# A change to a kernel

A Trainium2 kernel in Tile. Each change is traced through the code before it is run; then its result is given, and at the end why.

## The reference

~~~python
import numpy as np
import jax
import jax.numpy as jnp
def _softmax(x, axis=-1):
    return jax.nn.softmax(x, axis=axis)
def _gelu(x):
    return jax.nn.gelu(x, approximate=True)
def _silu(x):
    return jax.nn.silu(x)
def _sigmoid(x):
    return jax.nn.sigmoid(x)
def _layernorm(x, axis=-1, eps=1e-05):
    m = jnp.mean(x, axis=axis, keepdims=True)
    v = jnp.var(x, axis=axis, keepdims=True)
    return (x - m) / jnp.sqrt(v + eps)
def _scatter_add(tgt, idx, src, axis=0):
    return tgt.at[idx].add(src)
def _segment_sum(src, seg, n):
    return jax.ops.segment_sum(src, seg, n)
kernel_name = 'mk_prb_d1_jaxref_r4_9d34b8'
def setup_inputs(seed: int=0):
    np.random.seed(seed)
    _w = jnp.asarray
    def _L0_attn_setup():
        import jax, jax.numpy as jnp
        import numpy as np
        B, L, C, H, W = (4, 1024, 256, 16, 128)
        D = C // H
        STRIDE = W // 2
        def _local_attention(x, w_qkv, b_qkv, w_out, b_out):
            b, l, c = x.shape
            pad = -l % W
            x = jnp.pad(x, ((0, 0), (0, pad), (0, 0)))
            lp = l + pad
            qkv = (x @ w_qkv + b_qkv).reshape(b, lp, 3, H, D).transpose(2, 0, 3, 1, 4)
            q, k, v = (qkv[0], qkv[1], qkv[2])
            nw = (lp - W) // STRIDE + 1
            idx = jnp.arange(nw)[:, None] * STRIDE + jnp.arange(W)[None, :]
            qw = q[:, :, idx, :]
            kw = k[:, :, idx, :]
            vw = v[:, :, idx, :]
            scores = jnp.einsum('bhnqd,bhnkd->bhnqk', qw, kw) / jnp.sqrt(jnp.float32(D))
            probs = jax.nn.softmax(scores, axis=-1)
            ow = jnp.einsum('bhnqk,bhnkd->bhnqd', probs, vw)
            o = ow.transpose(0, 2, 3, 1, 4).reshape(b, nw * W, c)
            o = o @ w_out + b_out
            return o[:, :l, :]
        key = jax.random.key(seed)
        k0, k1, k2 = jax.random.split(key, 3)
        s = 0.02
        return {'x': jax.random.normal(k0, (B, L, C), jnp.float32), 'w_qkv': jax.random.normal(k1, (C, 3 * C), jnp.float32) * s, 'b_qkv': jnp.zeros((3 * C,), jnp.float32), 'w_out': jax.random.normal(k2, (C, C), jnp.float32) * s, 'b_out': jnp.zeros((C,), jnp.float32)}
    _L0_attn_in = _L0_attn_setup()
    def _L0_ffn_setup():
        import jax, jax.numpy as jnp
        import numpy as np
        TOP_K = 2
        key = jax.random.key(seed)
        k1, k2, k3, k4 = jax.random.split(key, 4)
        B, T, D, H, E = (2, 512, 256, 512, 8)
        x = jax.random.normal(k1, (B, T, D), dtype=jnp.float32)
        w12 = jax.random.normal(k2, (E, 2 * H, D), dtype=jnp.float32) * D ** (-0.5)
        w3 = jax.random.normal(k3, (E, D, H), dtype=jnp.float32) * H ** (-0.5)
        gate_w = jax.random.normal(k4, (E, D), dtype=jnp.float32) * D ** (-0.5)
        return {'x': x, 'w12': w12, 'w3': w3, 'gate_w': gate_w}
    _L0_ffn_in = _L0_ffn_setup()
    _d = {'L0_attn_x': _L0_attn_in['x'], 'L0_attn_w_qkv': _L0_attn_in['w_qkv'], 'L0_attn_b_qkv': _L0_attn_in['b_qkv'], 'L0_attn_w_out': _L0_attn_in['w_out'], 'L0_attn_b_out': _L0_attn_in['b_out'], 'L0_ffn_w12': _L0_ffn_in['w12'], 'L0_ffn_w3': _L0_ffn_in['w3'], 'L0_ffn_gate_w': _L0_ffn_in['gate_w']}
    _x0 = _d['L0_attn_x']
    _d['L0_attn_x'] = jax.random.normal(jax.random.fold_in(jax.random.key(seed), 1), (8, 512, 256), dtype=_x0.dtype)
    del _x0
    return _d
def reference(L0_attn_x, L0_attn_w_qkv, L0_attn_b_qkv, L0_attn_w_out, L0_attn_b_out, L0_ffn_w12, L0_ffn_w3, L0_ffn_gate_w):
    def _L0_attn_ref(x, w_qkv, b_qkv, w_out, b_out):
        import jax, jax.numpy as jnp
        import numpy as np
        B, L, C, H, W = (4, 1024, 256, 16, 128)
        D = C // H
        STRIDE = W // 2
        def _local_attention(x, w_qkv, b_qkv, w_out, b_out):
            b, l, c = x.shape
            pad = -l % W
            x = jnp.pad(x, ((0, 0), (0, pad), (0, 0)))
            lp = l + pad
            qkv = (x @ w_qkv + b_qkv).reshape(b, lp, 3, H, D).transpose(2, 0, 3, 1, 4)
            q, k, v = (qkv[0], qkv[1], qkv[2])
            nw = (lp - W) // STRIDE + 1
            idx = jnp.arange(nw)[:, None] * STRIDE + jnp.arange(W)[None, :]
            qw = q[:, :, idx, :]
            kw = k[:, :, idx, :]
            vw = v[:, :, idx, :]
            scores = jnp.einsum('bhnqd,bhnkd->bhnqk', qw, kw) / jnp.sqrt(jnp.float32(D))
            probs = jax.nn.softmax(scores, axis=-1)
            ow = jnp.einsum('bhnqk,bhnkd->bhnqd', probs, vw)
            o = ow.transpose(0, 2, 3, 1, 4).reshape(b, nw * W, c)
            o = o @ w_out + b_out
            return o[:, :l, :]
        return _local_attention(x, w_qkv, b_qkv, w_out, b_out)
    def _L0_ffn_ref(x, w12, w3, gate_w):
        import jax, jax.numpy as jnp
        import numpy as np
        TOP_K = 2
        E = gate_w.shape[0]
        H = w3.shape[-1]
        scores = jnp.einsum('btd,ed->bte', x, gate_w)
        topk_scores, topk_idx = jax.lax.top_k(scores, TOP_K)
        topk_probs = jax.nn.softmax(topk_scores, axis=-1)
        total_probs = jnp.sum(jax.nn.one_hot(topk_idx, E, dtype=topk_probs.dtype) * topk_probs[..., None], axis=-2)
        h12 = jnp.einsum('btd,ehd->bteh', x, w12)
        h1, h2 = (h12[..., :H], h12[..., H:])
        hidden = jax.nn.silu(h1) * h2
        expert_out = jnp.einsum('bteh,edh->bted', hidden, w3)
        y = jnp.sum(total_probs[..., None] * expert_out, axis=-2)
        return y
    x = L0_attn_x
    xn = _layernorm(x, axis=-1)
    x = x + _L0_attn_ref(xn, L0_attn_w_qkv, L0_attn_b_qkv, L0_attn_w_out, L0_attn_b_out) + _L0_ffn_ref(xn, L0_ffn_w12, L0_ffn_w3, L0_ffn_gate_w)
    return x
_drawn_inputs = setup_inputs
def setup_inputs(seed=0):
    import zlib
    import numpy as np
    out = dict(_drawn_inputs(seed))
    spreads = {'L0_attn_b_qkv': (0.0, 0.285), 'L0_attn_b_out': (0.0, 0.1)}
    factors = {'L0_attn_w_qkv': 7.014}
    for name, (base, spread) in spreads.items():
        noise = np.random.default_rng([zlib.crc32(name.encode()), seed]).standard_normal(out[name].shape)
        drawn = base * np.exp(spread * noise) if base else spread * noise
        out[name] = jnp.asarray(drawn.astype(out[name].dtype))
    for name, factor in factors.items():
        out[name] = (out[name] * factor).astype(out[name].dtype)
    return out
~~~

## The kernel

This version passes the check below.

~~~python
from contextlib import ExitStack
import concourse.bass as bass
import concourse.tile as tile
from concourse import mybir
from concourse.masks import make_identity
from concourse._compat import with_exitstack
F32 = mybir.dt.float32
AF = mybir.ActivationFunctionType
ALU = mybir.AluOpType
AX = mybir.AxisListType
PSUM = bass.MemoryType.PSUM
P = 128
B, L, C = 8, 512, 256
HEADS, D = 16, 16
W, STRIDE = 128, 64
NWIN = L // W
LQ = (NWIN - 1) * STRIDE + W
E, FF = 8, 512
KC = C // P
FC = FF // P
NT = L // P
HP = 32
NJ = P // HP
NG = HEADS // NJ
VW = 18
EPS = 1e-5
MASKED = -1e38
@with_exitstack
def tile_attn_moe_block(
    ctx: ExitStack,
    tc: tile.TileContext,
    x: bass.AP,
    w_qk: bass.AP,
    b_qk: bass.AP,
    w_v: bass.AP,
    b_v: bass.AP,
    w_out: bass.AP,
    b_out: bass.AP,
    w12t: bass.AP,
    w3t: bass.AP,
    gate_wt: bass.AP,
    out: bass.AP,
):
    nc = tc.nc
    const = ctx.enter_context(tc.tile_pool(name="const", bufs=1))
    res = ctx.enter_context(tc.tile_pool(name="res", bufs=1))
    wpool = ctx.enter_context(tc.tile_pool(name="w", bufs=2))
    lnp = ctx.enter_context(tc.tile_pool(name="ln", bufs=2))
    small = ctx.enter_context(tc.tile_pool(name="small", bufs=2))
    ffn = ctx.enter_context(tc.tile_pool(name="ffn", bufs=2))
    att = ctx.enter_context(tc.tile_pool(name="att", bufs=2))
    ps_h = ctx.enter_context(tc.tile_pool(name="ps_h", bufs=3, space=PSUM))
    ps_y = ctx.enter_context(tc.tile_pool(name="ps_y", bufs=2, space=PSUM))
    ps_s = ctx.enter_context(tc.tile_pool(name="ps_s", bufs=2, space=PSUM))
    ps_m = ctx.enter_context(tc.tile_pool(name="ps_m", bufs=1, space=PSUM))
    acc = [res.tile([P, NT, C], F32, tag=f"acc{b}", name=f"acc{b}") for b in range(B)]
    xnT = [res.tile([P, KC, L], F32, tag=f"xnT{b}", name=f"xnT{b}") for b in range(B)]
    prob = [res.tile([P, NT, E], F32, tag=f"prob{b}", name=f"prob{b}") for b in range(B)]
    def load_x(b):
        nc.sync.dma_start(out=acc[b], in_=x[b].rearrange("(t p) c -> p t c", p=P))
    def load_expert(e):
        w12 = wpool.tile([P, KC, 2 * FF], F32, tag="w12", name=f"w12_{e}")
        nc.sync.dma_start(out=w12, in_=w12t[e].rearrange("(k p) h -> p k h", p=P))
        w3 = wpool.tile([P, FC, C], F32, tag="w3", name=f"w3_{e}")
        nc.sync.dma_start(out=w3, in_=w3t[e].rearrange("(k p) c -> p k c", p=P))
        return w12, w3
    load_x(0)
    gw = const.tile([P, KC, E], F32, name="gw")
    nc.gpsimd.dma_start(out=gw, in_=gate_wt.rearrange("(k p) e -> p k e", p=P))
    experts = [load_expert(0)]
    load_x(1)
    wqk = const.tile([P, KC, 2, NG, P], F32, name="wqk")
    nc.gpsimd.dma_start(
        out=wqk, in_=w_qk.rearrange("(k p) s g m -> p k s g m", p=P)
    )
    wv = const.tile([P, KC, HEADS * VW], F32, name="wv")
    nc.gpsimd.dma_start(out=wv, in_=w_v.rearrange("(k p) m -> p k m", p=P))
    wo = const.tile([P, KC, C], F32, name="wo")
    nc.gpsimd.dma_start(out=wo, in_=w_out.rearrange("(k p) c -> p k c", p=P))
    bqk = const.tile([P, 2 * NG], F32, name="bqk")
    nc.gpsimd.dma_start(out=bqk, in_=b_qk)
    bv = const.tile([P, HEADS * VW], F32, name="bv")
    nc.gpsimd.dma_start(out=bv, in_=b_v.partition_broadcast(P))
    bo = const.tile([P, C], F32, name="bo")
    nc.gpsimd.dma_start(out=bo, in_=b_out.partition_broadcast(P))
    for b in range(2, B):
        load_x(b)
    ident = const.tile([P, P], F32, name="ident")
    make_identity(nc, ident)
    eps = const.tile([P, 1], F32, name="eps")
    nc.gpsimd.memset(eps, EPS)
    order = const.tile([P, E], F32, name="order")
    for e in range(E):
        nc.gpsimd.memset(order[:, e : e + 1], float(e - E))
    order_b = order.unsqueeze(1).to_broadcast([P, NT, E])
    mpads = []
    for i in range(2):
        mpad = const.tile([P, NG, P], F32, tag=f"mpad{i}", name=f"mpad{i}")
        nc.gpsimd.memset(mpad, 0.0)
        mpads.append(mpad)
    def over_e(t):
        return t.unsqueeze(2).to_broadcast([P, NT, E])
    def first_best(s, tag):
        m = small.tile([P, NT], F32, tag=f"m{tag}", name=f"m{tag}")
        nc.vector.tensor_reduce(m, s, AX.X, ALU.max)
        hit = small.tile([P, NT, E], F32, tag="hit", name="hit")
        nc.vector.tensor_tensor(hit, s, over_e(m), ALU.is_ge)
        nc.vector.tensor_tensor(hit, hit, order_b, ALU.mult)
        first = small.tile([P, NT], F32, tag="first", name="first")
        nc.vector.tensor_reduce(first, hit, AX.X, ALU.min)
        one = small.tile([P, NT, E], F32, tag=f"one{tag}", name=f"one{tag}")
        nc.vector.tensor_tensor(one, order_b, over_e(first), ALU.is_equal)
        return m, one
    def prologue(b):
        mv = small.tile([P, NT, 2], F32, tag="mv", name="mv")
        for t in range(NT):
            st = small.tile([P, 6], F32, tag="st", name="st")
            nc.vector.bn_stats(st, acc[b][:, t, :])
            nc.vector.bn_aggr(mv[:, t, :], st)
        rstd = small.tile([P, NT], F32, tag="rstd", name="rstd")
        nc.scalar.activation(rstd, mv[:, :, 1], AF.Sqrt, bias=eps)
        nc.vector.reciprocal(rstd, rstd)
        xn = lnp.tile([P, NT, C], F32, tag="xn", name="xn")
        for t in range(NT):
            nc.vector.tensor_scalar(
                xn[:, t, :],
                acc[b][:, t, :],
                mv[:, t, 0:1],
                rstd[:, t : t + 1],
                ALU.subtract,
                ALU.mult,
            )
        nc.gpsimd.tensor_tensor(
            acc[b], acc[b], bo.unsqueeze(1).to_broadcast([P, NT, C]), ALU.add
        )
        for k in range(KC):
            pt = ps_s.tile([P, L], F32, tag="s", name="pt")
            for t in range(NT):
                nc.tensor.transpose(
                    pt[:, t * P : (t + 1) * P], xn[:, t, k * P : (k + 1) * P], ident
                )
            nc.scalar.copy(xnT[b][:, k, :], pt)
        pg = ps_m.tile([P, 512], F32, tag="m", name="pg")
        for t in range(NT):
            for k in range(KC):
                nc.tensor.matmul(
                    pg[:, t * E : (t + 1) * E],
                    xnT[b][:, k, t * P : (t + 1) * P],
                    gw[:, k, :],
                    start=(k == 0),
                    stop=(k == KC - 1),
                )
        s = small.tile([P, NT, E], F32, tag="score", name="score")
        nc.vector.tensor_copy(s.rearrange("p t e -> p (t e)"), pg[:, : NT * E])
        m1, one1 = first_best(s, "a")
        rest = small.tile([P, NT, E], F32, tag="rest", name="rest")
        nc.vector.scalar_tensor_tensor(rest, one1, MASKED, s, ALU.mult, ALU.add)
        m2, one2 = first_best(rest, "b")
        p2 = small.tile([P, NT], F32, tag="p2", name="p2")
        nc.vector.tensor_tensor(p2, m2, m1, ALU.subtract)
        nc.scalar.activation(p2, p2, AF.Exp)
        p1 = small.tile([P, NT], F32, tag="p1", name="p1")
        nc.vector.tensor_scalar(p1, p2, 1.0, None, ALU.add)
        nc.vector.reciprocal(p1, p1)
        nc.vector.tensor_tensor(p2, p2, p1, ALU.mult)
        nc.vector.tensor_tensor(one1, one1, over_e(p1), ALU.mult)
        nc.vector.tensor_tensor(one2, one2, over_e(p2), ALU.mult)
        nc.vector.tensor_tensor(prob[b], one1, one2, ALU.add)
    def attention():
        for b in range(B):
            qT = att.tile([P, NG, LQ], F32, tag="qT", name=f"qT{b}")
            kT = att.tile([P, NG, LQ], F32, tag="kT", name=f"kT{b}")
            for g in range(NG):
                for side, dst in ((0, qT), (1, kT)):
                    pq = ps_m.tile([P, 512], F32, tag="m", name="pq")
                    for k in range(KC):
                        nc.tensor.matmul(
                            pq[:, :LQ],
                            wqk[:, k, side, g, :],
                            xnT[b][:, k, :LQ],
                            start=(k == 0),
                            stop=(k == KC - 1),
                        )
                    bias = bqk[:, side * NG + g : side * NG + g + 1]
                    if side == 0:
                        nc.vector.tensor_scalar(
                            dst[:, g, :], pq[:, :LQ], bias, D**-0.5, ALU.add, ALU.mult
                        )
                    else:
                        nc.scalar.activation(
                            dst[:, g, :], pq[:, :LQ], AF.Identity, bias=bias
                        )
                    yield
            for n in range(NWIN):
                yield from window(b, n, qT, kT)
    def window(b, n, qT, kT):
        w0 = n * STRIDE
        pv = ps_m.tile([P, 512], F32, tag="m", name="pval")
        for k in range(KC):
            nc.tensor.matmul(
                pv[:, : HEADS * VW],
                xnT[b][:, k, w0 : w0 + W],
                wv[:, k, :],
                start=(k == 0),
                stop=(k == KC - 1),
            )
        v = att.tile([P, HEADS, VW], F32, tag="v", name="v")
        nc.vector.tensor_tensor(
            v.rearrange("p h d -> p (h d)"), pv[:, : HEADS * VW], bv, ALU.add
        )
        yield
        mpad = mpads[n % 2]
        for j in range(NJ):
            rows = slice(j * HP, (j + 1) * HP)
            sc = ps_s.tile([P, NG, W], F32, tag="s", name="sc")
            for g in range(NG):
                nc.tensor.matmul(
                    sc[:, g, :],
                    qT[rows, g, w0 : w0 + W],
                    kT[rows, g, w0 : w0 + W],
                    start=True,
                    stop=True,
                )
            nc.vector.tensor_reduce(
                mpad[:, :, j * HP + D], sc, AX.X, ALU.max, negate=True
            )
            yield
        pm = ps_m.tile([P, 512], F32, tag="m", name="pm")
        for g in range(NG):
            nc.tensor.transpose(pm[:, g * P : (g + 1) * P], mpad[:, g, :], ident)
        qa = att.tile([P, NG, W], F32, tag="qa", name="qa")
        nc.vector.tensor_tensor(
            qa, pm.rearrange("p (g q) -> p g q", g=NG), qT[:, :, w0 : w0 + W], ALU.add
        )
        yield
        pr = att.tile([P, NJ, NG, W], F32, tag="pr", name="pr")
        for j in range(NJ):
            rows = slice(j * HP, (j + 1) * HP)
            st = ps_s.tile([P, NG, W], F32, tag="s", name="scT")
            for g in range(NG):
                nc.tensor.matmul(
                    st[:, g, :],
                    kT[rows, g, w0 : w0 + W],
                    qa[rows, g, :],
                    start=True,
                    stop=True,
                )
            nc.scalar.activation(pr[:, j, :, :], st, AF.Exp)
            yield
        po = ps_m.tile([P, 512], F32, tag="m", name="po")
        pw = po[:, : HEADS * VW].rearrange("p (h d) -> p h d", h=HEADS)
        for j in range(NJ):
            for g in range(NG):
                h = g * NJ + j
                nc.tensor.matmul(
                    pw[:, h, :], pr[:, j, g, :], v[:, h, :], start=True, stop=True
                )
        rden = att.tile([P, HEADS], F32, tag="rden", name="rden")
        nc.vector.reciprocal(rden, pw[:, :, D])
        o = att.tile([P, HEADS, D], F32, tag="o", name="o")
        nc.vector.tensor_tensor(
            o, pw[:, :, :D], rden.unsqueeze(2).to_broadcast([P, HEADS, D]), ALU.mult
        )
        yield
        pt = ps_m.tile([P, 512], F32, tag="m", name="pot")
        of = o.rearrange("p h d -> p (h d)")
        for k in range(KC):
            nc.tensor.transpose(
                pt[:, k * P : (k + 1) * P], of[:, k * P : (k + 1) * P], ident
            )
        oT = att.tile([P, KC, W], F32, tag="oT", name="oT")
        nc.scalar.copy(oT.rearrange("p k q -> p (k q)"), pt[:, : KC * W])
        yield
        pp = ps_m.tile([P, 512], F32, tag="m", name="pp")
        for k in range(KC):
            nc.tensor.matmul(
                pp[:, :C], oT[:, k, :], wo[:, k, :], start=(k == 0), stop=(k == KC - 1)
            )
        nc.vector.tensor_tensor(acc[b][:, n, :], pp[:, :C], acc[b][:, n, :], ALU.add)
        yield
    def hidden(w12, b, f, hid):
        ph = []
        for half in range(2):
            p = ps_h.tile([P, L], F32, tag="h", name=f"h{half + 1}")
            col = half * FF + f * P
            for k in range(KC):
                nc.tensor.matmul(
                    p,
                    w12[:, k, col : col + P],
                    xnT[b][:, k, :],
                    start=(k == 0),
                    stop=(k == KC - 1),
                )
            ph.append(p)
        s = ffn.tile([P, L], F32, tag="silu", name="silu", bufs=3)
        nc.scalar.activation(s, ph[0], AF.Silu)
        nc.vector.tensor_tensor(hid[:, f, :], ph[1], s, ALU.mult)
    def project(w3, e, b, t, hid):
        p = ps_y.tile([P, C], F32, tag="y", name="y")
        for f in range(FC):
            nc.tensor.matmul(
                p,
                hid[:, f, t * P : (t + 1) * P],
                w3[:, f, :],
                start=(f == 0),
                stop=(f == FC - 1),
            )
        nc.vector.scalar_tensor_tensor(
            acc[b][:, t, :],
            p,
            prob[b][:, t, e : e + 1],
            acc[b][:, t, :],
            ALU.mult,
            ALU.add,
        )
    def store(b):
        nc.sync.dma_start(out=out[b].rearrange("(t p) c -> p t c", p=P), in_=acc[b])
    prologue(0)
    prologue(1)
    stages = attention()
    units = [(e, b) for e in range(E) for b in range(B)]
    before = None
    for e, b in [*units, (None, None)]:
        if e is not None:
            if b == 0 and e + 1 < E:
                experts.append(load_expert(e + 1))
            hid = ffn.tile([P, FC, L], F32, tag="hid", name=f"hid_{e}_{b}")
            if e == 0 and b + 2 < B:
                prologue(b + 2)
        for i in range(FC):
            if e is not None:
                hidden(experts[e][0], b, i, hid)
                next(stages, None)
            if before is not None:
                pe, pb, phid = before
                project(experts[pe][1], pe, pb, i, phid)
                next(stages, None)
        if before is not None and before[0] == E - 1:
            store(before[1])
        before = (e, b, hid) if e is not None else None
    for _ in stages:
        raise AssertionError("attention must end among the experts")
def kernel(
    L0_attn_x,
    L0_attn_w_qkv,
    L0_attn_b_qkv,
    L0_attn_w_out,
    L0_attn_b_out,
    L0_ffn_w12,
    L0_ffn_w3,
    L0_ffn_gate_w,
):
    import numpy as np
    import concourse.bacc as bacc
    from concourse.bass_utils import run_bass_kernel_spmd
    w_qkv = np.asarray(L0_attn_w_qkv).reshape(C, 3, HEADS, D)
    b_qkv = np.asarray(L0_attn_b_qkv).reshape(3, HEADS, D)
    f32 = np.float32
    w_qk = np.zeros((C, 2, HEADS, HP), f32)
    w_qk[..., :D] = w_qkv[:, :2]
    b_qk = np.zeros((2, HEADS, HP), f32)
    b_qk[..., :D] = b_qkv[:2]
    b_qk[1, :, D] = 1.0
    w_v = np.zeros((C, HEADS, VW), f32)
    w_v[..., :D] = w_qkv[:, 2]
    b_v = np.zeros((HEADS, VW), f32)
    b_v[..., :D] = b_qkv[2]
    b_v[:, D] = 1.0
    ins = {
        "x": np.asarray(L0_attn_x),
        "w_qk": w_qk.reshape(C, 2, NG, P),
        "b_qk": b_qk.reshape(2 * NG, P).T,
        "w_v": w_v.reshape(C, HEADS * VW),
        "b_v": b_v.reshape(HEADS * VW),
        "w_out": np.asarray(L0_attn_w_out),
        "b_out": np.asarray(L0_attn_b_out),
        "w12t": np.asarray(L0_ffn_w12).transpose(0, 2, 1),
        "w3t": np.asarray(L0_ffn_w3).transpose(0, 2, 1),
        "gate_wt": np.asarray(L0_ffn_gate_w).T,
    }
    nc = bacc.Bacc("TRN2", target_bir_lowering=False, num_devices=1)
    arrays, args = {}, []
    for name, a in ins.items():
        a = np.ascontiguousarray(a)
        arrays[f"in_{name}"] = a
        args.append(
            nc.dram_tensor(
                f"in_{name}", a.shape, mybir.dt.from_np(a.dtype), kind="ExternalInput"
            ).ap()
        )
    args.append(nc.dram_tensor("out_0", (B, L, C), F32, kind="ExternalOutput").ap())
    with tile.TileContext(nc) as tc:
        tile_attn_moe_block(tc, *args)
    r = run_bass_kernel_spmd(nc, [arrays], core_ids=[0])
    return r.results[0]["out_0"]
~~~

## The check

Each version is built for the chip and then run in the instruction-level simulator with its race detector on. The run must end, and the outputs must be finite and agree with the reference within bounds. A version can fail by a data race, a semaphore race, a deadlock, NaN or inf, wrong values, a read of memory that it has not written, or a refusal by the build. The simulator fills memory that was never written with NaN and refuses most reads of bytes that still belong to an earlier tile. Tile gives a tile its slot at its first write; tiles of one tag take their slots in the order in which the code first writes them, while other ready work may be reordered; a deadlock over slots is found when the kernel is built. The race detector takes semaphore waits and drains, with what follows from them, as order. Queue order serves between TensorE's matmuls and transposes, except in the row-tile case below; on another engine it does not order a compute instruction's write after an earlier compute instruction's read, whatever the distance. It also counts as data races, when nothing orders them, two engines on one PSUM bank and 32-partition quadrant, reads included; two matmuls from different row tiles of one tiling mode into one bank and quadrant; and two Pool instructions in which different Q7 cores both read or both write the same 16 partitions, the cores being counted from each operand's start partition. A wait on an engine's compute instruction covers its earlier compute instructions. Most reads of SBUF or PSUM bytes last written under another tensor's name are refused, padding included.

## Change 1, to the kernel above

~~~diff
--- before.py
+++ after.py
@@ -5,10 +5,13 @@
 from concourse.masks import make_identity
 from concourse._compat import with_exitstack
 F32 = mybir.dt.float32
+I32 = mybir.dt.int32
 AF = mybir.ActivationFunctionType
 ALU = mybir.AluOpType
 AX = mybir.AxisListType
 PSUM = bass.MemoryType.PSUM
+DRAM = bass.MemoryType.DRAM
+PE = mybir.EngineType.PE
 P = 128
 B, L, C = 8, 512, 256
 HEADS, D = 16, 16
@@ -25,6 +28,12 @@
 VW = 18
 EPS = 1e-5
 MASKED = -1e38
+TT = B * NT
+SLOTS = 2 * TT + E - 1
+W3AT = KC * 2 * FF
+EW = W3AT + FC * C
+FIRST = 6
+SCAN = 16
 @with_exitstack
 def tile_attn_moe_block(
     ctx: ExitStack,
@@ -44,31 +53,29 @@
     nc = tc.nc
     const = ctx.enter_context(tc.tile_pool(name="const", bufs=1))
     res = ctx.enter_context(tc.tile_pool(name="res", bufs=1))
-    wpool = ctx.enter_context(tc.tile_pool(name="w", bufs=2))
-    lnp = ctx.enter_context(tc.tile_pool(name="ln", bufs=2))
     small = ctx.enter_context(tc.tile_pool(name="small", bufs=2))
-    ffn = ctx.enter_context(tc.tile_pool(name="ffn", bufs=2))
-    att = ctx.enter_context(tc.tile_pool(name="att", bufs=2))
-    ps_h = ctx.enter_context(tc.tile_pool(name="ps_h", bufs=3, space=PSUM))
+    k4 = ctx.enter_context(tc.tile_pool(name="k4", bufs=2))
+    k5 = ctx.enter_context(tc.tile_pool(name="k5", bufs=4))
+    k2 = ctx.enter_context(tc.tile_pool(name="k2", bufs=9))
+    k1 = ctx.enter_context(tc.tile_pool(name="k1", bufs=12))
+    ps_h = ctx.enter_context(tc.tile_pool(name="ps_h", bufs=4, space=PSUM))
+    ps_m = ctx.enter_context(tc.tile_pool(name="ps_m", bufs=2, space=PSUM))
     ps_y = ctx.enter_context(tc.tile_pool(name="ps_y", bufs=2, space=PSUM))
-    ps_s = ctx.enter_context(tc.tile_pool(name="ps_s", bufs=2, space=PSUM))
-    ps_m = ctx.enter_context(tc.tile_pool(name="ps_m", bufs=1, space=PSUM))
-    acc = [res.tile([P, NT, C], F32, tag=f"acc{b}", name=f"acc{b}") for b in range(B)]
-    xnT = [res.tile([P, KC, L], F32, tag=f"xnT{b}", name=f"xnT{b}") for b in range(B)]
-    prob = [res.tile([P, NT, E], F32, tag=f"prob{b}", name=f"prob{b}") for b in range(B)]
-    def load_x(b):
-        nc.sync.dma_start(out=acc[b], in_=x[b].rearrange("(t p) c -> p t c", p=P))
-    def load_expert(e):
-        w12 = wpool.tile([P, KC, 2 * FF], F32, tag="w12", name=f"w12_{e}")
-        nc.sync.dma_start(out=w12, in_=w12t[e].rearrange("(k p) h -> p k h", p=P))
-        w3 = wpool.tile([P, FC, C], F32, tag="w3", name=f"w3_{e}")
-        nc.sync.dma_start(out=w3, in_=w3t[e].rearrange("(k p) c -> p k c", p=P))
-        return w12, w3
-    load_x(0)
+    dram = ctx.enter_context(tc.tile_pool(name="dram", bufs=1, space=DRAM))
+    xg = dram.tile([SLOTS * P, C], F32, name="xg")
+    yg = dram.tile([SLOTS * P, C], F32, name="yg")
+    rd = [dram.tile([NT, P, C], F32, tag=f"rd{b}", name=f"rd{b}") for b in range(B)]
+    wall = res.tile([P, E * EW], F32, name="wall")
+    x_all = wall[:, : TT * C].rearrange("p (t c) -> p t c", c=C)
+    xn_all = wall[:, 5 * EW : 5 * EW + TT * C].rearrange("p (t c) -> p t c", c=C)
+    xnT = [res.tile([P, KC, LQ], F32, tag=f"xnT{b}", name=f"xnT{b}") for b in range(B)]
+    for b in range(B):
+        nc.sync.dma_start(
+            out=x_all[:, b * NT : (b + 1) * NT, :],
+            in_=x[b].rearrange("(t p) c -> p t c", p=P),
+        )
     gw = const.tile([P, KC, E], F32, name="gw")
     nc.gpsimd.dma_start(out=gw, in_=gate_wt.rearrange("(k p) e -> p k e", p=P))
-    experts = [load_expert(0)]
-    load_x(1)
     wqk = const.tile([P, KC, 2, NG, P], F32, name="wqk")
     nc.gpsimd.dma_start(
         out=wqk, in_=w_qk.rearrange("(k p) s g m -> p k s g m", p=P)
@@ -83,8 +90,6 @@
     nc.gpsimd.dma_start(out=bv, in_=b_v.partition_broadcast(P))
     bo = const.tile([P, C], F32, name="bo")
     nc.gpsimd.dma_start(out=bo, in_=b_out.partition_broadcast(P))
-    for b in range(2, B):
-        load_x(b)
     ident = const.tile([P, P], F32, name="ident")
     make_identity(nc, ident)
     eps = const.tile([P, 1], F32, name="eps")
@@ -92,108 +97,233 @@
     order = const.tile([P, E], F32, name="order")
     for e in range(E):
         nc.gpsimd.memset(order[:, e : e + 1], float(e - E))
-    order_b = order.unsqueeze(1).to_broadcast([P, NT, E])
+    order_b = order.unsqueeze(1).to_broadcast([P, TT, E])
     mpads = []
     for i in range(2):
         mpad = const.tile([P, NG, P], F32, tag=f"mpad{i}", name=f"mpad{i}")
         nc.gpsimd.memset(mpad, 0.0)
         mpads.append(mpad)
-    def over_e(t):
-        return t.unsqueeze(2).to_broadcast([P, NT, E])
-    def first_best(s, tag):
-        m = small.tile([P, NT], F32, tag=f"m{tag}", name=f"m{tag}")
-        nc.vector.tensor_reduce(m, s, AX.X, ALU.max)
-        hit = small.tile([P, NT, E], F32, tag="hit", name="hit")
-        nc.vector.tensor_tensor(hit, s, over_e(m), ALU.is_ge)
-        nc.vector.tensor_tensor(hit, hit, order_b, ALU.mult)
-        first = small.tile([P, NT], F32, tag="first", name="first")
-        nc.vector.tensor_reduce(first, hit, AX.X, ALU.min)
-        one = small.tile([P, NT, E], F32, tag=f"one{tag}", name=f"one{tag}")
-        nc.vector.tensor_tensor(one, order_b, over_e(first), ALU.is_equal)
-        return m, one
+    ones = const.tile([P, P], F32, name="ones")
+    nc.gpsimd.memset(ones, 1.0)
+    earlier = const.tile([P, P], F32, name="earlier")
+    nc.gpsimd.affine_select(
+        out=earlier,
+        in_=ones,
+        compare_op=ALU.is_gt,
+        fill=0.0,
+        base=0,
+        pattern=[[1, P]],
+        channel_multiplier=-1,
+    )
+    counti = const.tile([P, SLOTS], I32, name="counti")
+    nc.gpsimd.iota(counti, pattern=[[1, SLOTS]], base=0, channel_multiplier=0)
+    count = const.tile([P, SLOTS], F32, name="count")
+    nc.gpsimd.tensor_copy(count, counti)
+    scores = ps_y.tile([P, TT, E], F32, tag="y", name="scores")
     def prologue(b):
+        xt = x_all[:, b * NT : (b + 1) * NT, :]
+        xn = xn_all[:, b * NT : (b + 1) * NT, :]
         mv = small.tile([P, NT, 2], F32, tag="mv", name="mv")
         for t in range(NT):
             st = small.tile([P, 6], F32, tag="st", name="st")
-            nc.vector.bn_stats(st, acc[b][:, t, :])
+            nc.vector.bn_stats(st, xt[:, t, :])
             nc.vector.bn_aggr(mv[:, t, :], st)
         rstd = small.tile([P, NT], F32, tag="rstd", name="rstd")
         nc.scalar.activation(rstd, mv[:, :, 1], AF.Sqrt, bias=eps)
         nc.vector.reciprocal(rstd, rstd)
-        xn = lnp.tile([P, NT, C], F32, tag="xn", name="xn")
         for t in range(NT):
             nc.vector.tensor_scalar(
                 xn[:, t, :],
-                acc[b][:, t, :],
+                xt[:, t, :],
                 mv[:, t, 0:1],
                 rstd[:, t : t + 1],
                 ALU.subtract,
                 ALU.mult,
             )
-        nc.gpsimd.tensor_tensor(
-            acc[b], acc[b], bo.unsqueeze(1).to_broadcast([P, NT, C]), ALU.add
-        )
+        rest = k4.tile([P, KC, L], F32, tag="k4", name="xnTall")
         for k in range(KC):
-            pt = ps_s.tile([P, L], F32, tag="s", name="pt")
+            pt = ps_h.tile([P, L], F32, tag="h", name="pt")
             for t in range(NT):
                 nc.tensor.transpose(
                     pt[:, t * P : (t + 1) * P], xn[:, t, k * P : (k + 1) * P], ident
                 )
-            nc.scalar.copy(xnT[b][:, k, :], pt)
-        pg = ps_m.tile([P, 512], F32, tag="m", name="pg")
+            nc.scalar.copy(rest[:, k, :], pt)
+        nc.gpsimd.tensor_copy(xnT[b], rest[:, :, :LQ])
         for t in range(NT):
             for k in range(KC):
                 nc.tensor.matmul(
-                    pg[:, t * E : (t + 1) * E],
-                    xnT[b][:, k, t * P : (t + 1) * P],
+                    scores[:, b * NT + t, :],
+                    rest[:, k, t * P : (t + 1) * P],
                     gw[:, k, :],
                     start=(k == 0),
                     stop=(k == KC - 1),
                 )
-        s = small.tile([P, NT, E], F32, tag="score", name="score")
-        nc.vector.tensor_copy(s.rearrange("p t e -> p (t e)"), pg[:, : NT * E])
-        m1, one1 = first_best(s, "a")
-        rest = small.tile([P, NT, E], F32, tag="rest", name="rest")
+    def over_e(t):
+        return t.unsqueeze(2).to_broadcast([P, TT, E])
+    desk = [
+        wall[:, TT * C + i * TT * E : TT * C + (i + 1) * TT * E].rearrange(
+            "p (t e) -> p t e", e=E
+        )
+        for i in range(6)
+    ]
+    idx = [const.tile([P, TT], I32, tag=f"idx{i}", name=f"idx{i}") for i in range(2)]
+    p1 = const.tile([P, TT], F32, name="p1")
+    p2 = const.tile([P, TT], F32, name="p2")
+    expert = const.tile([P, SLOTS], I32, name="expert")
+    def route():
+        s, hit, one1, rest, one2, both = desk
+        m1 = small.tile([P, TT], F32, tag="m1", name="m1")
+        m2 = small.tile([P, TT], F32, tag="m2", name="m2")
+        first = small.tile([P, TT], F32, tag="first", name="first")
+        def first_best(sc, m, one):
+            nc.vector.tensor_reduce(m, sc, AX.X, ALU.max)
+            nc.vector.tensor_tensor(hit, sc, over_e(m), ALU.is_ge)
+            nc.vector.tensor_tensor(hit, hit, order_b, ALU.mult)
+            nc.vector.tensor_reduce(first, hit, AX.X, ALU.min)
+            nc.vector.tensor_tensor(one, order_b, over_e(first), ALU.is_equal)
+        nc.vector.tensor_copy(s, scores)
+        first_best(s, m1, one1)
         nc.vector.scalar_tensor_tensor(rest, one1, MASKED, s, ALU.mult, ALU.add)
-        m2, one2 = first_best(rest, "b")
-        p2 = small.tile([P, NT], F32, tag="p2", name="p2")
+        first_best(rest, m2, one2)
+        nc.vector.tensor_tensor(both, one1, one2, ALU.add)
+        scan = []
+        for i in range(2):
+            t = const.tile([P, SCAN + TT, E], F32, tag=f"scan{i}", name=f"scan{i}")
+            nc.gpsimd.memset(t[:, :SCAN, :], 0.0)
+            scan.append(t)
+        nc.vector.tensor_copy(scan[0][:, SCAN:, :], both)
+        step, a = 1, 0
+        while step < TT:
+            nc.vector.tensor_tensor(
+                scan[1 - a][:, SCAN:, :],
+                scan[a][:, SCAN:, :],
+                scan[a][:, SCAN - step : SCAN + TT - step, :],
+                ALU.add,
+            )
+            step, a = 2 * step, 1 - a
+        pr = ps_m.tile([P, TT + 1, E], F32, tag="m", name="rank")
+        nc.tensor.matmul(
+            pr.rearrange("p t e -> p (t e)"),
+            ones,
+            scan[a][:, SCAN - 1 :, :].rearrange("p t e -> p (t e)"),
+            start=True,
+            stop=False,
+            skip_group_check=True,
+        )
+        nc.tensor.matmul(
+            pr[:, :TT, :].rearrange("p t e -> p (t e)"),
+            earlier,
+            both.rearrange("p t e -> p (t e)"),
+            start=False,
+            stop=True,
+            skip_group_check=True,
+        )
         nc.vector.tensor_tensor(p2, m2, m1, ALU.subtract)
         nc.scalar.activation(p2, p2, AF.Exp)
-        p1 = small.tile([P, NT], F32, tag="p1", name="p1")
         nc.vector.tensor_scalar(p1, p2, 1.0, None, ALU.add)
         nc.vector.reciprocal(p1, p1)
         nc.vector.tensor_tensor(p2, p2, p1, ALU.mult)
-        nc.vector.tensor_tensor(one1, one1, over_e(p1), ALU.mult)
-        nc.vector.tensor_tensor(one2, one2, over_e(p2), ALU.mult)
-        nc.vector.tensor_tensor(prob[b], one1, one2, ALU.add)
-    def attention():
-        for b in range(B):
-            qT = att.tile([P, NG, LQ], F32, tag="qT", name=f"qT{b}")
-            kT = att.tile([P, NG, LQ], F32, tag="kT", name=f"kT{b}")
-            for g in range(NG):
-                for side, dst in ((0, qT), (1, kT)):
-                    pq = ps_m.tile([P, 512], F32, tag="m", name="pq")
-                    for k in range(KC):
-                        nc.tensor.matmul(
-                            pq[:, :LQ],
-                            wqk[:, k, side, g, :],
-                            xnT[b][:, k, :LQ],
-                            start=(k == 0),
-                            stop=(k == KC - 1),
-                        )
-                    bias = bqk[:, side * NG + g : side * NG + g + 1]
-                    if side == 0:
-                        nc.vector.tensor_scalar(
-                            dst[:, g, :], pq[:, :LQ], bias, D**-0.5, ALU.add, ALU.mult
-                        )
-                    else:
-                        nc.scalar.activation(
-                            dst[:, g, :], pq[:, :LQ], AF.Identity, bias=bias
-                        )
-                    yield
-            for n in range(NWIN):
-                yield from window(b, n, qT, kT)
-    def window(b, n, qT, kT):
+        full = small.tile([P, E, TT], F32, tag="full", name="full", bufs=1)
+        nc.vector.scalar_tensor_tensor(
+            full,
+            count[:, :TT].unsqueeze(1).to_broadcast([P, E, TT]),
+            float(P),
+            pr[:, TT, :].unsqueeze(2).to_broadcast([P, E, TT]),
+            ALU.mult,
+            ALU.is_lt,
+        )
+        tiles = [
+            const.tile([P, E + E], F32, tag=f"tiles{i}", name=f"tiles{i}")
+            for i in range(2)
+        ]
+        for t in tiles:
+            nc.gpsimd.memset(t[:, :E], 0.0)
+        nc.vector.tensor_reduce(tiles[0][:, E:], full, AX.X, ALU.add)
+        step, i = 1, 0
+        while step < E:
+            nc.vector.tensor_tensor(
+                tiles[1 - i][:, E:],
+                tiles[i][:, E:],
+                tiles[i][:, E - step : 2 * E - step],
+                ALU.add,
+            )
+            step, i = 2 * step, 1 - i
+        base = tiles[i][:, E - 1 : 2 * E - 1]
+        slot = hit
+        nc.vector.scalar_tensor_tensor(
+            slot,
+            base.unsqueeze(1).to_broadcast([P, TT, E]),
+            float(P),
+            pr[:, :TT, :],
+            ALU.mult,
+            ALU.add,
+        )
+        for one, ix in ((one1, idx[0]), (one2, idx[1])):
+            nc.vector.tensor_tensor(one, one, slot, ALU.mult)
+            nc.vector.tensor_reduce(first, one, AX.X, ALU.add)
+            nc.vector.tensor_copy(ix, first)
+        ge = small.tile([P, SLOTS, E - 1], F32, tag="ge", name="ge", bufs=1)
+        nc.vector.tensor_tensor(
+            ge,
+            count.unsqueeze(2).to_broadcast([P, SLOTS, E - 1]),
+            base[:, 1:].unsqueeze(1).to_broadcast([P, SLOTS, E - 1]),
+            ALU.is_ge,
+        )
+        ef = small.tile([P, SLOTS], F32, tag="ef", name="ef", bufs=1)
+        nc.vector.tensor_reduce(ef, ge, AX.X, ALU.add)
+        nc.vector.tensor_scalar(expert, ef, float(EW), None, ALU.mult)
+    def dispatch():
+        for t in range(TT):
+            for ix in idx:
+                nc.gpsimd.indirect_dma_start(
+                    out=xg,
+                    out_offset=bass.IndirectOffsetOnAxis(ap=ix[:, t : t + 1], axis=0),
+                    in_=xn_all[:, t, :],
+                    in_offset=None,
+                )
+    def load_experts():
+        for e in range(E):
+            at = e * EW
+            nc.sync.dma_start(
+                out=wall[:, at : at + W3AT].rearrange("p (k h) -> p k h", k=KC),
+                in_=w12t[e].rearrange("(k p) h -> p k h", p=P),
+            )
+            nc.sync.dma_start(
+                out=wall[:, at + W3AT : at + EW].rearrange("p (k c) -> p k c", k=FC),
+                in_=w3t[e].rearrange("(k p) c -> p k c", p=P),
+            )
+    def attention(b):
+        xb = k4.tile([P, NT, C], F32, tag="k4", name=f"xb{b}")
+        nc.sync.dma_start(out=xb, in_=x[b].rearrange("(t p) c -> p t c", p=P))
+        nc.gpsimd.tensor_tensor(
+            xb, xb, bo.unsqueeze(1).to_broadcast([P, NT, C]), ALU.add
+        )
+        qT = k5.tile([P, NG, LQ], F32, tag="k5", name=f"qT{b}")
+        kT = k5.tile([P, NG, LQ], F32, tag="k5", name=f"kT{b}")
+        for g in range(NG):
+            for side, dst in ((0, qT), (1, kT)):
+                pq = ps_m.tile([P, 512], F32, tag="m", name="pq")
+                for k in range(KC):
+                    nc.tensor.matmul(
+                        pq[:, :LQ],
+                        wqk[:, k, side, g, :],
+                        xnT[b][:, k, :],
+                        start=(k == 0),
+                        stop=(k == KC - 1),
+                    )
+                bias = bqk[:, side * NG + g : side * NG + g + 1]
+                if side == 0:
+                    nc.vector.tensor_scalar(
+                        dst[:, g, :], pq[:, :LQ], bias, D**-0.5, ALU.add, ALU.mult
+                    )
+                else:
+                    nc.scalar.activation(
+                        dst[:, g, :], pq[:, :LQ], AF.Identity, bias=bias
+                    )
+                yield
+        for n in range(NWIN):
+            yield from window(b, n, qT, kT, xb)
+    def window(b, n, qT, kT, xb):
         w0 = n * STRIDE
         pv = ps_m.tile([P, 512], F32, tag="m", name="pval")
         for k in range(KC):
@@ -204,15 +334,15 @@
                 start=(k == 0),
                 stop=(k == KC - 1),
             )
-        v = att.tile([P, HEADS, VW], F32, tag="v", name="v")
+        v = k1.tile([P, HEADS, VW], F32, tag="k1", name="v")
         nc.vector.tensor_tensor(
             v.rearrange("p h d -> p (h d)"), pv[:, : HEADS * VW], bv, ALU.add
         )
         yield
-        mpad = mpads[n % 2]
+        mpad = mpads[b % 2]
         for j in range(NJ):
             rows = slice(j * HP, (j + 1) * HP)
-            sc = ps_s.tile([P, NG, W], F32, tag="s", name="sc")
+            sc = ps_h.tile([P, NG, W], F32, tag="h", name="sc")
             for g in range(NG):
                 nc.tensor.matmul(
                     sc[:, g, :],
@@ -228,15 +358,15 @@
         pm = ps_m.tile([P, 512], F32, tag="m", name="pm")
         for g in range(NG):
             nc.tensor.transpose(pm[:, g * P : (g + 1) * P], mpad[:, g, :], ident)
-        qa = att.tile([P, NG, W], F32, tag="qa", name="qa")
+        qa = k2.tile([P, NG, W], F32, tag="k2", name="qa")
         nc.vector.tensor_tensor(
             qa, pm.rearrange("p (g q) -> p g q", g=NG), qT[:, :, w0 : w0 + W], ALU.add
         )
         yield
-        pr = att.tile([P, NJ, NG, W], F32, tag="pr", name="pr")
+        prs = []
         for j in range(NJ):
             rows = slice(j * HP, (j + 1) * HP)
-            st = ps_s.tile([P, NG, W], F32, tag="s", name="scT")
+            st = ps_h.tile([P, NG, W], F32, tag="h", name="scT")
             for g in range(NG):
                 nc.tensor.matmul(
                     st[:, g, :],
@@ -245,101 +375,164 @@
                     start=True,
                     stop=True,
                 )
-            nc.scalar.activation(pr[:, j, :, :], st, AF.Exp)
+            pr = k2.tile([P, NG, W], F32, tag="k2", name="pr")
+            nc.scalar.activation(pr, st, AF.Exp)
+            prs.append(pr)
             yield
-        po = ps_m.tile([P, 512], F32, tag="m", name="po")
+        po = ps_y.tile([P, 512], F32, tag="y", name="po")
         pw = po[:, : HEADS * VW].rearrange("p (h d) -> p h d", h=HEADS)
         for j in range(NJ):
             for g in range(NG):
                 h = g * NJ + j
                 nc.tensor.matmul(
-                    pw[:, h, :], pr[:, j, g, :], v[:, h, :], start=True, stop=True
-                )
-        rden = att.tile([P, HEADS], F32, tag="rden", name="rden")
+                    pw[:, h, :], prs[j][:, g, :], v[:, h, :], start=True, stop=True
+                )
+        rden = small.tile([P, HEADS], F32, tag="rden", name="rden")
         nc.vector.reciprocal(rden, pw[:, :, D])
-        o = att.tile([P, HEADS, D], F32, tag="o", name="o")
+        o = k1.tile([P, HEADS, D], F32, tag="k1", name="o")
         nc.vector.tensor_tensor(
             o, pw[:, :, :D], rden.unsqueeze(2).to_broadcast([P, HEADS, D]), ALU.mult
         )
         yield
-        pt = ps_m.tile([P, 512], F32, tag="m", name="pot")
+        pt = ps_y.tile([P, 512], F32, tag="y", name="pot")
         of = o.rearrange("p h d -> p (h d)")
         for k in range(KC):
             nc.tensor.transpose(
                 pt[:, k * P : (k + 1) * P], of[:, k * P : (k + 1) * P], ident
             )
-        oT = att.tile([P, KC, W], F32, tag="oT", name="oT")
+        oT = k1.tile([P, KC, W], F32, tag="k1", name="oT")
         nc.scalar.copy(oT.rearrange("p k q -> p (k q)"), pt[:, : KC * W])
         yield
-        pp = ps_m.tile([P, 512], F32, tag="m", name="pp")
+        pp = ps_y.tile([P, 512], F32, tag="y", name="pp")
         for k in range(KC):
             nc.tensor.matmul(
                 pp[:, :C], oT[:, k, :], wo[:, k, :], start=(k == 0), stop=(k == KC - 1)
             )
-        nc.vector.tensor_tensor(acc[b][:, n, :], pp[:, :C], acc[b][:, n, :], ALU.add)
+        r = k1.tile([P, C], F32, tag="k1", name="r")
+        nc.vector.tensor_tensor(r, pp[:, :C], xb[:, n, :], ALU.add)
+        nc.sync.dma_start(out=rd[b][n], in_=r)
         yield
-    def hidden(w12, b, f, hid):
+    def fetch(i):
+        g = k1.tile([P, C], F32, tag="k1", name="xgt")
+        nc.sync.dma_start(out=g, in_=xg[i * P : (i + 1) * P, :])
+        return g
+    def turn(g):
+        pt = ps_m.tile([P, 512], F32, tag="m", name="pxg")
+        for k in range(KC):
+            nc.tensor.transpose(
+                pt[:, k * P : (k + 1) * P], g[:, k * P : (k + 1) * P], ident
+            )
+        gT = k1.tile([P, KC, P], F32, tag="k1", name="xgT")
+        nc.scalar.copy(gT.rearrange("p k t -> p (k t)"), pt[:, : KC * P])
+        return gT
+    def hidden(gT, at):
         ph = []
         for half in range(2):
-            p = ps_h.tile([P, L], F32, tag="h", name=f"h{half + 1}")
-            col = half * FF + f * P
+            p = ps_h.tile([P, FF], F32, tag="h", name=f"h{half + 1}")
             for k in range(KC):
                 nc.tensor.matmul(
                     p,
-                    w12[:, k, col : col + P],
-                    xnT[b][:, k, :],
+                    gT[:, k, :],
+                    wall[:, bass.ds(at + (k * 2 * FF + half * FF), FF)],
                     start=(k == 0),
                     stop=(k == KC - 1),
                 )
             ph.append(p)
-        s = ffn.tile([P, L], F32, tag="silu", name="silu", bufs=3)
+        s = k2.tile([P, FF], F32, tag="k2", name="silu")
         nc.scalar.activation(s, ph[0], AF.Silu)
-        nc.vector.tensor_tensor(hid[:, f, :], ph[1], s, ALU.mult)
-    def project(w3, e, b, t, hid):
-        p = ps_y.tile([P, C], F32, tag="y", name="y")
+        hid = k2.tile([P, FF], F32, tag="k2", name="hid")
+        nc.vector.tensor_tensor(hid, ph[1], s, ALU.mult)
+        return hid
+    def turn_hidden(hid):
+        pt = ps_m.tile([P, 512], F32, tag="m", name="phid")
+        for f in range(FC):
+            nc.tensor.transpose(
+                pt[:, f * P : (f + 1) * P], hid[:, f * P : (f + 1) * P], ident
+            )
+        hT = k2.tile([P, FC, P], F32, tag="k2", name="hidT")
+        nc.scalar.copy(hT.rearrange("p f t -> p (f t)"), pt)
+        return hT
+    def project(i, hT, at):
+        py = ps_y.tile([P, 512], F32, tag="y", name="py")
         for f in range(FC):
             nc.tensor.matmul(
-                p,
-                hid[:, f, t * P : (t + 1) * P],
-                w3[:, f, :],
+                py[:, :C],
+                hT[:, f, :],
+                wall[:, bass.ds(at + (W3AT + f * C), C)],
                 start=(f == 0),
                 stop=(f == FC - 1),
             )
-        nc.vector.scalar_tensor_tensor(
-            acc[b][:, t, :],
-            p,
-            prob[b][:, t, e : e + 1],
-            acc[b][:, t, :],
-            ALU.mult,
-            ALU.add,
-        )
-    def store(b):
-        nc.sync.dma_start(out=out[b].rearrange("(t p) c -> p t c", p=P), in_=acc[b])
-    prologue(0)
-    prologue(1)
-    stages = attention()
-    units = [(e, b) for e in range(E) for b in range(B)]
-    before = None
-    for e, b in [*units, (None, None)]:
-        if e is not None:
-            if b == 0 and e + 1 < E:
-                experts.append(load_expert(e + 1))
-            hid = ffn.tile([P, FC, L], F32, tag="hid", name=f"hid_{e}_{b}")
-            if e == 0 and b + 2 < B:
-                prologue(b + 2)
-        for i in range(FC):
-            if e is not None:
-                hidden(experts[e][0], b, i, hid)
-                next(stages, None)
+        y = k1.tile([P, C], F32, tag="k1", name="y")
+        nc.vector.tensor_copy(y, py[:, :C])
+        nc.sync.dma_start(out=yg[i * P : (i + 1) * P, :], in_=y)
+    def where(i):
+        return nc.values_load(
+            expert[0:1, i : i + 1],
+            engines=(PE,),
+            min_val=0,
+            max_val=(E - 1) * EW,
+            skip_runtime_bounds_check_because="a count of at most E - 1 times EW",
+        )
+    def experts():
+        got = [fetch(0), fetch(1)]
+        turned = turn(got[0])
+        at = where(0)
+        before = None
+        for i in range(SLOTS):
+            if i + 2 < SLOTS:
+                got.append(fetch(i + 2))
+            hid = hidden(turned, at)
+            if i + 1 < SLOTS:
+                turned = turn(got[i + 1])
+                after = where(i + 1)
             if before is not None:
-                pe, pb, phid = before
-                project(experts[pe][1], pe, pb, i, phid)
-                next(stages, None)
-        if before is not None and before[0] == E - 1:
-            store(before[1])
-        before = (e, b, hid) if e is not None else None
-    for _ in stages:
-        raise AssertionError("attention must end among the experts")
+                project(*before)
+            before = (i, turn_hidden(hid), at)
+            at = after
+        project(*before)
+    def combine(b, t):
+        T = b * NT + t
+        r = k1.tile([P, C], F32, tag="k1", name="rc")
+        nc.sync.dma_start(out=r, in_=rd[b][t])
+        for ix, p in zip(idx, (p1, p2)):
+            g = k1.tile([P, C], F32, tag="k1", name="yt")
+            nc.gpsimd.indirect_dma_start(
+                out=g,
+                out_offset=None,
+                in_=yg,
+                in_offset=bass.IndirectOffsetOnAxis(ap=ix[:, T : T + 1], axis=0),
+            )
+            nc.vector.scalar_tensor_tensor(
+                r, g, p[:, T : T + 1], r, ALU.mult, ALU.add
+            )
+        nc.sync.dma_start(out=out[b, t * P : (t + 1) * P, :], in_=r)
+    def together(gens):
+        gens = list(gens)
+        live = []
+        while gens or live:
+            while gens and len(live) < 2:
+                live.append(gens.pop(0))
+            for g in list(live):
+                if next(g, live) is live:
+                    live.remove(g)
+            yield
+    for b in range(B):
+        prologue(b)
+    route()
+    dispatch()
+    load_experts()
+    for _ in together(attention(b) for b in range(FIRST)):
+        pass
+    experts()
+    done = [(b, t) for b in range(FIRST) for t in range(NT)]
+    for n, _ in enumerate(together(attention(b) for b in range(FIRST, B))):
+        if n % 2 and done:
+            combine(*done.pop(0))
+    for b, t in done:
+        combine(b, t)
+    for b in range(FIRST, B):
+        for t in range(NT):
+            combine(b, t)
 def kernel(
     L0_attn_x,
     L0_attn_w_qkv,
~~~

### Trace

1. The hunks in order.
- Constants: TT = 32, SLOTS = 2·32 + 7 = 71, W3AT = 2048, EW = 3072, FIRST = 6, SCAN = 16.
- Pools: `k4` (2), `k5` (4), `k2` (9), `k1` (12); PSUM 4 + 2 + 2 banks; DRAM tiles `xg`, `yg` of 9088 rows, and `rd`.
- `wall` holds x, xn and the routing desk, later all the experts.
- Constants for counting: `ones`, `earlier`, `count`.
- `prologue` writes xn, `xnT` (320 columns) and `scores`.
- `route` computes slots, probabilities and `expert`; `dispatch` scatters into `xg`.
- `attention`/`window` run two batches at once, with `mpads[b % 2]`, and store to `rd`.
- `fetch`, `turn`, `hidden`, `turn_hidden`, `project`, `where`, `experts` walk 71 slots.
- `combine` gathers two `yg` rows per token and stores the output.

2. Does SBUF fit? In bytes per partition, padded to 32: wall 98304; xnT 8·2560 = 20480; const 25088; small 2·544 + 1024 + 2016 + 288 = 4416; k4 8192; k5 4·5120 = 20480; k2 9·2048 = 18432; k1 12·1152 = 13824. The sum is 209216 against about 208 KiB, so it fits with about 3,600 to spare. PSUM takes exactly eight banks, each tile at most 2 KiB.

3. Do the parts of `wall` overlap? x occupies elements 0 to 8191, the desk 8192 to 9727, xn 15360 to 23551. They are disjoint, under one tensor name. `load_experts` overwrites them after `dispatch` in program order, so Tile tracks the write after the scatter reads. The largest dynamic read ends at 7·3072 + 2048 + 4·256 = 24576, exactly the end of the tile.

4. Are the scores right in a shared bank? For each (b, t), k = 0 starts and k = 1 accumulates before the next group starts. The Trainium skill's PSUM page says a start clears bits and not data, so closed groups survive. `scores` keeps one `ps_y` slot through `route`, and no other "y" tile is first written until the windows.

5. Is the rank right? `scan[0][SCAN:]` holds 32 tiles, and steps 1, 2, 4, 8, 16 read no lower than index 0, which the memset zeroed. The moving view from SCAN − 1 has 33 entries: entry t sums the tiles before t, entry 32 is the total. The start matmul covers 264 columns; the second adds `earlier` to the first 256. `affine_select` keeps 1 where column − partition > 0, so it counts earlier partitions. The rank is exclusive.

6. Are slot and expert right? `full` counts the integers c below 32 with 128·c < total, which is ceil(total/128) while the total is at most 4096. The scan over eight with zeros in front gives an exclusive `base` at E − 1. `slot` is 128·base + rank. `expert` counts bases 1 to 7 not above i, times 3072; a slot past the used ones gets 7·3072. The vector instructions here each take at most one PSUM tensor. The index arithmetic closes.

7. Can the slots deadlock? Two attentions run in lockstep. In `k2` the writes are qa0, qa1, then pr pairs for j = 0 to 3; the tenth is pr1 at j = 3. It needs qa0's slot, whose last readers are the j = 3 matmuls of batch 0, written earlier and not waiting on that tenth tile. `k5` holds exactly two qT and two kT, and `k4` two xb. `k1` per pair uses v, o, oT and r, eight of twelve. In `experts` about three fetched tiles, a gT and a y are alive, and silu, hid and hT stay under nine. No cycle.

8. Does `mpads[b % 2]` still separate the concurrent batches? The pairs are (0,1), (2,3), (4,5), (6,7), of opposite parity. Within a batch, window n + 1 rewrites after the transposes of window n, a tracked order. Row tiles of different j write separate `ps_h` tiles, and a reused bank waits for its reader's release.

9. Who writes every row of `xg` before it is read? The only writer is `dispatch`:
`out=xg, out_offset=bass.IndirectOffsetOnAxis(ap=ix[:, t : t + 1], axis=0)`.
It runs 32·2 = 64 scatters of 128 rows, so 8192 distinct rows. The reader is
`nc.sync.dma_start(out=g, in_=xg[i * P : (i + 1) * P, :])`
for i = 0 to 70, which is all 9088 rows. No memset or fill of `xg` is in the diff.

10. Could the difference be empty? 9088 − 8192 = 896 rows have no writer on any routing, since a scatter writes one row per assignment. If expert 0 got, say, 1000 assignments, it would take 8 slots, rows 0 to 1023, and rows 1000 to 1023 would stay unwritten; `fetch(7)` reads them. Even were every count a multiple of 128, slots 64 to 70 would be wholly unwritten, and the loop has no skip by the number of used slots. So at least one fetch reads bytes the kernel never wrote, on every schedule.

11. Does the author's design make those rows harmless? Their results go to `yg` rows that `idx` never names, and hidden rows are independent per token. However, if nothing refuses the read, the NaN filling passes through `turn`, where a padding row is one of the transpose's partitions, then through `hidden`, Silu and `project`. Whether the transpose spreads NaN to other tokens the Trainium skill does not settle. The read itself already is of memory never written, before any of that arithmetic.

12. Remaining places. `yg` is written for all 71 slots before `combine` gathers from it, and `rd[b][n]` is stored for n = 0 to 3 before its load. `values_load` reads a written int32 cell on partition 0. The PE is the only user of that register, matching its only dynamic operands. The two accumulations into r in `combine` chain through tracked dependencies. `done` holds 24 tiles and the leftovers are combined after the loop, so the whole output is stored.

13. Weighing: build, slots, routing and order appear sound. The certain fault is that `fetch` reads 896 rows of `xg` that no scatter fills. The forecast is a read of unwritten memory at the first fetched tile with padding; NaN on the way is the second reading of the same fault, should the DRAM read itself not be refused.

Verdict before the run: it reads memory that it has not written, or goes out of bounds (chance of passing: 9 in 100).

### Result

The version produced NaN or inf.

~~~text
NonfiniteError: xg_87 has 24064 nan elements, 73.4375%
~~~

## Trying a fix

Steps 9 and 10 found this fault. `xg_87` is the DRAM tile `xg`; 24064 at 73.4375% means 32768 elements, one `fetch`, and 24064 / 256 = 94 unwritten rows beside 34 scattered ones. Zeros must be written to every slot before `dispatch`.

~~~diff
--- before.py
+++ after.py
@@ -104,4 +104,7 @@
         nc.gpsimd.memset(mpad, 0.0)
         mpads.append(mpad)
+    blank = mpads[0].rearrange("p g q -> p (g q)")[:, :C]
+    for i in range(SLOTS):
+        nc.sync.dma_start(out=xg[i * P : (i + 1) * P, :], in_=blank)
     ones = const.tile([P, P], F32, name="ones")
     nc.gpsimd.memset(ones, 1.0)
~~~

All 71 slots get zeros from `mpads[0]` before the scatters, which Tile must hold behind these overlapping writes; the attention's later writes to that pad wait for the reads. Zero rows stay finite through the transposes, Silu and `project`. No tile or SBUF byte is added. The risk is a second fault past the first padded fetch, such as a dynamic weight read or a gather, that the early stop hid. Chance of passing: 80 in 100.

The patched version passed the check.

The run confirms the cure: the 71 fills give every row of `xg` a value before the scatters, and padding rows now carry zeros; the patched version was not run on a chip. No dynamic read or gather failed behind the first fault. What is given up is early freedom: the scatters wait for the fills, and the fills for the memset of `mpads[0]`. Scattering, slots and the 71-slot loop stay.

## Why change 1 failed

The rule is from the check's text: memory never written is filled with NaN, and a version fails by NaN or by a read of memory that it has not written. Before the change there was no scatter and no padding row: each expert read `xnT`, which `prologue` wrote whole, so no read depended on the routing.

On a chip the harm is unclear. Finite leftovers would give results that nothing gathers; whether a leftover NaN in a padding row spreads to other tokens through `turn`'s transpose stays open. Not run on a chip.

The trace in hindsight. The cause was right, but the form of the failure was not: step 13 expected "a read of unwritten memory" as the report, with NaN as "the second reading"; the check reported NaN in `xg`. Steps 9 and 10 decided the cause.

Step 11's doubt about spreading stays open, since the message stops at `xg` and the patched version has no NaN there. Step 7 left `combine`'s `k1` tiles out of its count; the patched version's pass shows that the build finds no deadlock there.

To carry over. When a dense loop is replaced by scattering rows into padded blocks, compare the rows scattered with the rows read, and find who fills the difference; under this check an unfilled DRAM row was reported as NaN.
